# A change to a kernel

A Trainium2 kernel in raw Bass. Each change is traced through the code before it is run; then its result is given, and at the end why.

## The inputs

From the reference program:

~~~python
kernel_name = 'mk_decoder_preln_d1_seqx_r4_10c95d'
~~~

The reference program's inputs, by name, type and shape:

~~~text
x: float32 [16, 128, 512]
ctx_2048: float32 [16, 128, 512]
L0_attn_wq: float32 [2048, 512]
L0_attn_wk: float32 [2048, 512]
L0_attn_wv: float32 [2048, 512]
L0_attn_wo: float32 [512, 2048]
L0_attn_q_norm_w: float32 [128]
L0_attn_k_norm_w: float32 [128]
L0_attn_rope_cos: float32 [512, 64]
L0_attn_rope_sin: float32 [512, 64]
L0_xattn_w: float32 [512]
L0_xattn_u: float32 [512]
L0_ffn_gate_w: float32 [16, 512]
L0_ffn_w1: float32 [16, 704, 512]
L0_ffn_w2: float32 [16, 512, 352]
L0_ffn_shared_w1: float32 [1408, 512]
L0_ffn_shared_w2: float32 [512, 704]
~~~

## The kernel

This version passes the check below. Parts that the changes do not touch are left out, as marked.

~~~python
from contextlib import ExitStack
import concourse.bass as bass
# ... lines 3 to 8 stand in the diff
P = 128
B, T, D = 16, 128, 512
NH, DH = 16, 128
E, TOPK, I = 16, 6, 352
NE = E + 2
KC = D // P
HG = 2
NG = NH // HG
# ... lines 17 to 27 stand in the diff
TERMS = ((0, 0), (0, 1), (1, 0))
def wait(eng, sem, count):
    if not isinstance(count, int) or count > 0:
        eng.wait_ge(sem, count)
# ... lines 32 to 37 stand in the diff
        def sem(name):
            return ctx.enter_context(nc.semaphore(name))
        xres = sb("xres", [P, B, D])
        w_hl = [sb("w_hi", [P, 2, WCOLS], F32R), sb("w_lo", [P, 2, WCOLS], F32R)]
# ... lines 42 to 67 stand in the diff
        kS, oS, a2, e2, e2v, pS, qS, wrst = (seg(n) for n in ("kS", "oS", "a2", "e2", "e2v", "pS", "qS", "wrst"))
        dE, aA, vS = (sb(n, [P, KC * 2, T]) for n in ("dE", "aA", "vS"))
        wcol = sb("wcol", [P, KC])
# ... lines 71 to 92 stand in the diff
            if not isinstance(count, int):
                sites.append(sem_)
                dve.tensor_copy(hold[:, len(sites):len(sites) + 1], hold[:, 0:1])
        def ln_stats(dve, k, b, slot, used=0):
# ... lines 97 to 104 left out
            dve.tensor_scalar(rstd[:, slot, :], mv[:, slot, :, 1], LN_EPS, None, ALU.add).then_inc(var_done, 1)
        def ln_pool(pool, k, slot):
            pool.wait_ge(var_done, k + 1)
            pool.tensor_tensor(rstd[:, slot, :], rstd[:, slot, :], expo[:, 0:2], ALU.pow).then_inc(rstd_done, 1)
# ... lines 109 to 118 stand in the diff
                last = pe.transpose(out[:, c * P:(c + 1) * P], src(c), ident[:, :])
            last.then_inc(done, 1)
        def piece_act(act, even, par, gpar, at):
            act.wait_ge(piece_in[par], 8 * even + 16)
            act.activation(w_hl[0][:, gpar, at], raw[:, par, :], ACT.Copy).then_inc(piece_hi, 1)
        def piece_pool(pool, number, par, gpar, at):
            pool.wait_ge(piece_hi, number + 1)
            pool.tensor_tensor(w_hl[1][:, gpar, at], raw[:, par, :], w_hl[0][:, gpar, at].bitcast(F32),
                               ALU.subtract).then_inc(piece_lo, 1)
# ... lines 128 to 131 left out
        ld_x0, ld_x1, ld_x, ld_c, ld_t, consts = sem("ld_x0"), sem("ld_x1"), sem("ld_x"), sem("ld_c"), sem("ld_t"), sem("consts")
        decay, gate_w = sem("decay"), sem("gate_w")
        xT_in = [sem("xT_in0"), sem("xT_in1")]
        trA, hiA, loA, stA, tabs = sem("trA"), sem("hiA"), sem("loA"), sem("stA"), sem("tabs")
# ... lines 136 to 144 left out
        with nc.Block() as block:
# ... lines 146 to 177 left out
            def _(act):
                def step(q, par, front, mid):
                    if mid:
                        for j in range(2):
                            act.wait_ge(trA, 2 * q + j + 1)
                            if j == 0 and not (isinstance(q, int) and q < 2):
# ... lines 184 to 190 stand in the diff
                normed_pairs(act, step)
                act.wait_ge(ld_c, 48)
                act.activation(gate_hl[:, 0, :, :], gate[:, :, :], ACT.Copy).then_inc(gate_w, 1)
            @block.gpsimd
            def _(pool):
                pool.memset(expo[:, :], -0.5).then_inc(consts, 1)
                pool.memset(ident[:, :], 0.0).then_inc(consts, 1)
                pool.wait_ge(consts, 2)
                pool.affine_select(out=ident[:, :], in_=ident[:, :], compare_op=ALU.not_equal, fill=1.0, base=0,
                                   pattern=[[-1, P]], channel_multiplier=1).then_inc(ident_done, 1)
# ... lines 201 to 210 stand in the diff
                    pool.memset(vE[:, par, 1, :, 128:130].bitcast(F32), 0.0).then_inc(consts, 1)
                def step(q, par, front, mid):
                    if front:
                        ln_pool(pool, q + 1, 0)
                    if mid:
                        for i in range(2):
                            piece_pool(pool, 2 * q + i, i, 0, bass.ds((2 * q + i) * PIECE, PIECE))
# ... lines 218 to 246 left out
            def _(pe):
                pe.wait_ge(ident_done, 1)
                def step(q, par, front, mid):
                    if front:
                        for j in range(2):
                            pe.wait_ge(ln_done, 2 * q + j + 3)
# ... lines 253 to 259 stand in the diff
         mask_done, ms_done, pw_done, rms_done, rot_done) = (sem(n) for n in (
             "qk_done", "s_done", "ot_done", "v_done", "wo_done", "pv_done", "t_done", "sq_done", "th_done",
# ... lines 262 to 264 left out
        S_, OT_, V_, Y_, O_, QT_ = bank[2:8]
        v_in = sem("v_in")
        LN_W, LN_LAST = NQ, 2 * NQ - 1
# ... lines 268 to 271 left out
            def group(base, gp, last):
                with eng.Fori(4, B - 1, 2) as b:
                    s = eng.snap(base + b)
                    step(s, 0, b, base, gp, gp, True, True, True, True)
                    step(s + 1, 1, b + 1, base, gp, gp, True, True, True, True)
                for i in range(3 if last else 4):
                    step(base + B + i, i % 2, i, base + B, 1 - gp, gp if i < 3 else 1 - gp,
                         not last, not last or i < 1, not last or i < 2, True)
# ... lines 280 to 284 left out
        with nc.Block() as block:
            @block.sync
            def _(sp):
                def step(s, par, b, first, fw, bw, front, mid, back, tail):
                    if not front:
                        return
                    if isinstance(s, int) and s == 2:
                        sp.wait_ge(stA, 16 * B)
                    if not (isinstance(s, int) and s < 2):
                        sp.wait_ge(v_done, s - 1)
# ... lines 295 to 300 stand in the diff
            def _(pe):
                def step(s, par, b, first, fw, bw, front, mid, back, tail):
                    if front:
                        if isinstance(b, int) and b == 0:
                            pe.wait_ge(piece_hi, s + B)
# ... lines 306 to 369 left out
            def _(act):
                def step(s, par, b, first, fw, bw, front, mid, back, tail):
# ... lines 372 to 386 left out
                    if mid:
# ... lines 388 to 393 left out
                        wait(act, p_lo, s - 1)
                        act.activation(ex, th, ACT.Exp, scale=CAP).then_inc(ex_done, 1)
# ... lines 396 to 402 stand in the diff
                    if isinstance(s, int) and s == NSTEP_B + 1:
                        dve.wait_ge(acc_done, NSTEP_B - 3)
                        ln_stats(dve, LN_W, 0, 0)
# ... lines 406 to 466 left out
            def _(pool):
                def step(s, par, b, first, fw, bw, front, mid, back, tail):
                    if front:
                        pool.wait_ge(ms_done, s + 1)
                        pool.tensor_tensor(rr[:, :], rr[:, :], expo[:, :], ALU.pow).then_inc(pw_done, 1)
                        wait(pool, th_done, 2 * s - 2)
                        pool.wait_ge(pw_done, s + 1)
                        pool.tensor_tensor(rk[:, par, :], rr[:, HG:4], kscale[:, :], ALU.mult).then_inc(rms_done, 1)
                        piece_pool(pool, s + B, par, 1 - fw, bass.ds(b * PIECE, PIECE))
                    if mid:
                        pool.wait_ge(ex_done, s)
# ... lines 478 to 483 stand in the diff
             sem(n) for n in (
                 "consW", "trK", "kT_in", "o_scan", "d2_done", "e2a_done", "d_done", "emin", "amin", "a2_done",
                 "e2_done", "aA_done", "dE_done", "e2v_done", "ev_done", "pscan", "qscan", "pm_done",
                 "qm_done", "num_done", "den_done", "rec_done", "y_done", "trY", "res_done", "trX", "hiW",
                 "loW", "stW", "lg_done", "lg_in"))
        fT_in = [sem("fT_in0"), sem("fT_in1")]
        g_done, u_done, ht_done, yF_done, tg_done, a1_done, hid_done, hT_hi, hT_lo, added, stored = (
            sem(n) for n in ("g_done", "u_done", "ht_done", "yF_done", "tg_done", "a1_done", "hid_done", "hT_hi",
                             "hT_lo", "added", "stored"))
        PF = B * (NG + 1)
# ... lines 494 to 513 left out
        def hidden_transposes(pe, out):
            for c in range(IC):
                last = pe.transpose(out[:, c * P:(c + 1) * P], hid[:, c * P:(c + 1) * P], ident[:, :])
            last.then_inc(ht_done, 1)
        def gate_out(act, src):
            act.activation(tg, src[:, 0:I], ACT.Tanh, scale=0.5).then_inc(tg_done, 1)
        def hidden_hi(act, src):
            act.activation(hT[:, 0, :], src[:, 0:IP], ACT.Copy).then_inc(hT_hi, 1)
        def hidden_lo(dve, src):
            dve.tensor_tensor(hT[:, 1, :], src[:, 0:IP], hT[:, 0, :].bitcast(F32), ALU.subtract).then_inc(hT_lo, 1)
        def gated(dve, src):
# ... lines 525 to 531 stand in the diff
        def mixed_pairs(eng, step):
            step(-1, True, False, False, False, False, False)
# ... lines 534 to 540 stand in the diff
            step(NQ + 1, False, False, False, True, False, False)
        EARLY = 2 * (NQ - 2)
        def call_front(q):
            return LN_W + (max(2 * q + 1, 0) if isinstance(q, int) else 2 * q + 1)
        def call_back(q):
            return LN_W + (min(2 * q, LN_LAST) if isinstance(q, int) else 2 * q)
        with nc.Block() as block:
# ... lines 548 to 574 left out
            def _(pe):
                def step(q, front, mid, back, routed, tail, rest):
                    s = 2 * q - 4
                    if rest:
                        pe.wait_ge(hid_done, s)
                        hidden_transposes(pe, G0_)
# ... lines 581 to 591 stand in the diff
                        pe.wait_ge(added, s - 1)
                        second(pe, 0, Y0_)
                    if tail:
                        if isinstance(q, int) and q == 2:
# ... lines 596 to 630 left out
            def _(act):
                def step(q, front, mid, back, routed, tail, rest):
# ... lines 633 to 654 left out
                    if rest:
                        act.wait_ge(ht_done, s)
                        hidden_hi(act, G0_)
                    if routed:
                        act.wait_ge(lg_done, 2 * q - 2)
# ... lines 660 to 668 stand in the diff
                            if j == 0 and routed:
                                act.wait_ge(stW, 32 * q - 32)
                            act.activation(stage[:, j, 0, :], bank[4 + j][:, :], ACT.Copy).then_inc(hiW, 1)
# ... lines 672 to 677 left out
                    if tail:
                        for i in range(2):
                            piece_act(act, s + PF, i, 1, bass.ds((s + i) * PIECE, PIECE))
                        act.wait_ge(g_done, s + 1)
                        wait(act, a1_done, s)
# ... lines 683 to 688 stand in the diff
                def step(q, front, mid, back, routed, tail, rest):
                    if mid:
                        pool.wait_ge(o_scan, q + 1)
                        pool.tensor_tensor(a2[:, :, 1:T + 1], oS[:, :, 0:T], oS[:, :, 1:T + 1],
# ... lines 693 to 717 left out
            def _(dve):
# ... lines 719 to 723 left out
                def step(q, front, mid, back, routed, tail, rest):
# ... lines 725 to 785 left out
                    if back:
                        for j in range(2):
                            dve.wait_ge(hiW, 2 * q + j - 1)
                            dve.tensor_tensor(stage[:, j, 1, :], bank[4 + j][:, :], stage[:, j, 0, :].bitcast(F32),
                                              ALU.subtract).then_inc(loW, 1)
                    if mid:
                        dve.wait_ge(rec_done, q + 1)
                        dve.wait_ge(num_done, q + 1)
# ... lines 794 to 803 stand in the diff
            dve.reduce_max(mx[:, :], lg[:, :, :], AX.X).then_inc(mx_done, 1)
            dve.wait_ge(run_done, 1)
            dve.memset(run[:, :, 0:1], 0.0).then_inc(run_done, 1)
# ... lines 807 to 827 left out
            dve.wait_ge(cnt_done, 1)
            dve.tensor_tensor(rank[:, :, :], rank[:, :, :], over(cnt[:, :]), ALU.add).then_inc(left_done, 1)
            dve.wait_ge(left_done, 1)
            dve.scalar_tensor_tensor(out=eq[:, :, :], in0=rank[:, :, :], scalar=TOPK + 0.5, in1=eq[:, :, :],
# ... lines 832 to 896 stand in the diff
                    if front:
# ... lines 898 to 940 stand in the diff
    from concourse.bass_utils import run_bass_kernel_spmd
    a = {k: np.asarray(v) for k, v in inputs.items()}
# ... lines 943 to 962 left out
    weights = np.stack(groups).reshape(len(groups), P, B, PIECE).transpose(0, 2, 1, 3).reshape(-1, P, PIECE)
# ... lines 964 to 984 left out
~~~

## The check

Each version is built for the chip and then run in the instruction-level simulator with its race detector on. The run must end, and the outputs must be finite and agree with the reference within bounds. A version can fail by a data race, a semaphore race, a deadlock, NaN or inf, wrong values, a read of memory that it has not written, or a refusal by the build. The simulator fills memory that was never written with NaN and refuses most reads of bytes that still belong to an earlier tile.

## Change 1, to the kernel above

~~~diff
--- before.py
+++ after.py
@@ -3,6 +3,7 @@
 from concourse import mybir
 F32 = mybir.dt.float32
 F32R = mybir.dt.float32r
+I32 = mybir.dt.int32
 ACT = mybir.ActivationFunctionType
 ALU = mybir.AluOpType
 AX = mybir.AxisListType
@@ -17,11 +18,14 @@
 IP = 384
 IC = IP // P
 NQ = B // 2
+NBLK = (B * T * TOPK + E * (P - 1)) // P
+NTAB = NBLK + 1
+NSH = (NE - E) * B
 WCOLS = KC * 2 * I + IC * D
 PIECE = WCOLS // B
 QK_COLS, V_COLS = KC * 512, KC * 256
 W2_AT = KC * 2 * I
-NSTEP_B, NSTEP_F = NG * B, NE * B
+NSTEP_B = NG * B
 LN_EPS, RMS_EPS = 1e-5, 1e-6
 SCALE, CAP = DH ** -0.5, 50.0
 NEG = -1e38
@@ -32,6 +36,8 @@
 def build(nc, x, ctxT, weights, qw, kw, cos, sin, wkv_w, wkv_u, gateT, out):
     xT_att = nc.dram_tensor("xT_att", (B, P, 2 * D), F32, kind="Internal").ap()
     xT_ffn = nc.dram_tensor("xT_ffn", (B, P, 2 * D), F32, kind="Internal").ap()
+    xg = nc.dram_tensor("xg", (NSTEP_B * P, D), F32, kind="Internal").ap()
+    yg = nc.dram_tensor("yg", (NBLK * P, D), F32, kind="Internal").ap()
     with ExitStack() as ctx:
         def sb(name, shape, dt=F32):
             return ctx.enter_context(nc.sbuf_tensor(name, shape, dt))
@@ -42,26 +48,18 @@
         raw = sb("raw", [P, 2, PIECE])
         xT = sb("xT", [P, 2, 2, D], F32R)
         ident = sb("ident", [P, P])
-        comb = sb("comb", [P, NE, B])
         expo = sb("expo", [P, 4])
         st6 = sb("st6", [P, 2, 2, 6])
         mv = sb("mv", [P, 2, 2, 2])
         rstd = sb("rstd", [P, 2, 2])
         nmean = sb("nmean", [P, 2, 2])
-        xn = sb("xn", [P, 2, 2, D])
         stage = sb("stage", [P, 2, 2, D], F32R)
-        qkT = sb("qkT", [P, 2, 512], F32R)
-        vE = sb("vE", [P, 2, 2, HG, 130], F32R)
-        pT = sb("pT", [P, 2, HG, T], F32R)
-        oT = sb("oT", [P, 2, HG, T], F32R)
         hT = sb("hT", [P, 2, IP], F32R)
-        rope = sb("rope", [P, NH * DH])
         ssq = sb("ssq", [P, 4])
         rr = sb("rr", [P, 4])
         rk = sb("rk", [P, 2, HG])
         rden = sb("rden", [P, HG])
         hold = sb("hold", [P, 32])
-        mask = sb("mask", [P, HG, T])
         kscale = sb("kscale", [P, HG])
         def seg(name):
             return sb(name, [P, KC * 2, T + 1])
@@ -71,22 +69,31 @@
         ucol = sb("ucol", [P, KC])
         gate = sb("gate", [P, KC, E])
         gate_hl = sb("gate_hl", [P, 2, KC, E], F32R)
-        lg, pr, gt, eq, rank, run = (sb(n, [P, B, E]) for n in ("lg", "pr", "gt", "eq", "rank", "run"))
-        m8 = sb("m8", [P, B, 8])
+        lg, pr = sb("lg", [P, B, E]), sb("pr", [P, B, E])
         mx, sm, rsm, cnt = (sb(n, [P, B]) for n in ("mx", "sm", "rsm", "cnt"))
+        early = ctx.enter_context(ExitStack())
+        def sb_early(name, shape, dt=F32):
+            return early.enter_context(nc.sbuf_tensor(name, shape, dt))
+        qkT = sb_early("qkT", [P, 2, 512], F32R)
+        vE = sb_early("vE", [P, 2, 2, HG, 130], F32R)
+        pT = sb_early("pT", [P, 2, HG, T], F32R)
+        oT = sb_early("oT", [P, 2, HG, T], F32R)
+        rope = sb_early("rope", [P, NH * DH])
+        mask = sb_early("mask", [P, HG, T])
+        xn = sb_early("xn", [P, 2, D])
         def flat(t):
             return t[:, :, :].rearrange("p a b -> p (a b)")
         sq, rot = flat(a2)[:, 0:512], flat(e2)[:, 0:512]
         th, ex, on = flat(e2v)[:, 0:256], flat(pS)[:, 0:256], flat(qS)[:, 0:256]
-        tg, a1, hid = rope[:, 0:I], rope[:, I:2 * I], rope[:, 2 * I:2 * I + IP]
         cos_in, sin_in = flat(kS)[:, 0:NH * DH // 2], flat(oS)[:, 0:NH * DH // 2]
+        blank = flat(aA)[:, D:2 * D]
         qw_in, kw_in = flat(dE)[:, 0:DH], flat(aA)[:, 0:DH]
         bank = [ctx.enter_context(nc.psum_tensor(f"bank{i}", [P, 512], F32)) for i in range(8)]
         piece_in = [sem("piece_in0"), sem("piece_in1")]
         piece_hi, piece_lo = sem("piece_hi"), sem("piece_lo")
         stats_done, aggr_done, rstd_done, ln_done = sem("stats_done"), sem("aggr_done"), sem("rstd_done"), sem("ln_done")
         var_done, mean_done, nm_done = sem("var_done"), sem("mean_done"), sem("nm_done")
-        ident_done = sem("ident_done")
+        ident_done, blanked, xg_zero = sem("ident_done"), sem("blanked"), sem("xg_zero")
         sites = []
         def wait_apart(dve, sem_, count):
             wait(dve, sem_, count)
@@ -109,10 +116,10 @@
             pool.wait_ge(mean_done, k + 1)
             pool.wait_ge(rstd_done, k + 1)
             pool.tensor_tensor(nmean[:, slot, :], nmean[:, slot, :], rstd[:, slot, :], ALU.mult).then_inc(nm_done, 1)
-        def ln_norm(act, k, b, slot):
+        def ln_norm(act, k, b, slot, to):
             act.wait_ge(nm_done, k + 1)
             for j in range(2):
-                act.activation(xn[:, slot, j, :], xres[:, b + j, :], ACT.Identity, bias=nmean[:, slot, j:j + 1],
+                act.activation(to[:, j, :], xres[:, b + j, :], ACT.Identity, bias=nmean[:, slot, j:j + 1],
                                scale=rstd[:, slot, j:j + 1]).then_inc(ln_done, 1)
         def transposes(pe, out, src, done):
             for c in range(KC):
@@ -184,7 +191,7 @@
                                 act.wait_ge(stA, 32 * q - 32)
                             act.activation(staging[par][:, j, 0, :], bank[j][:, :], ACT.Copy).then_inc(hiA, 1)
                     if front:
-                        ln_norm(act, q + 1, 2 * q + 2, 0)
+                        ln_norm(act, q + 1, 2 * q + 2, 0, xn)
                     if mid:
                         for i in range(2):
                             piece_act(act, 2 * q, i, 0, bass.ds((2 * q + i) * PIECE, PIECE))
@@ -201,10 +208,10 @@
                 pool.memset(mask[:, :, :], 1.0).then_inc(consts, 1)
                 pool.memset(kscale[:, :], SCALE / CAP).then_inc(consts, 1)
                 pool.memset(hold[:, :], 0.0).then_inc(consts, 1)
+                pool.memset(blank, 0.0).then_inc(blanked, 1)
                 pool.wait_ge(consts, 5)
                 pool.affine_select(out=mask[:, :, :], in_=mask[:, :, :], compare_op=ALU.is_ge, fill=0.0, base=0,
                                    pattern=[[0, HG], [1, T]], channel_multiplier=-1).then_inc(consts, 1)
-                pool.memset(comb[:, 0:NE - E, :], 0.5).then_inc(consts, 1)
                 for par in range(2):
                     pool.memset(vE[:, par, 0, :, 128:129].bitcast(F32), 1.0).then_inc(consts, 1)
                     pool.memset(vE[:, par, 0, :, 129:130].bitcast(F32), 0.0).then_inc(consts, 1)
@@ -253,7 +260,7 @@
                             if mid:
                                 pe.wait_ge(hiA, 2 * q + j + 1)
                                 pe.wait_ge(loA, 2 * q + j + 1)
-                            transposes(pe, bank[j], lambda c: xn[:, 0, j, c * P:(c + 1) * P], trA)
+                            transposes(pe, bank[j], lambda c: xn[:, j, c * P:(c + 1) * P], trA)
                 normed_pairs(pe, step)
         (qk_done, s_done, ot_done, v_done, wo_done, pv_done, t_done, sq_done, th_done, ex_done, oT_hi, p_hi,
          v_hi, qkT_hi, k_out, ss_done, oT_lo, p_lo, v_lo, acc_done, rden_done, on_done, qkT_lo,
@@ -295,6 +302,9 @@
                         sp.dma_start(flat_tile(xT[:, par, :, :]), xT_att[b]).then_inc(xT_in[par], 16)
                     wait(sp, piece_lo, B + s - 1)
                     sp.dma_start(raw[:, par, :], weights[s + B]).then_inc(piece_in[par], 16)
+                    if isinstance(s, int) and s == 0:
+                        sp.wait_ge(blanked, 1)
+                    sp.dma_start(xg[bass.ds(s * P, P), :], blank).then_inc(xg_zero, 16)
                 attention(sp, step)
                 sp.dma_start(vS[:, :, :].rearrange("p a t -> p (a t)"), ctxT[0]).then_inc(v_in, 16)
             @block.tensor
@@ -396,7 +406,6 @@
                         act.wait_ge(mask_done, s)
                         act.activation(pT[:, 0, :, :], heads(ex), ACT.Copy).then_inc(p_hi, 1)
                 attention(act, step)
-                ln_norm(act, LN_W, 0, 0)
             @block.vector
             def _(dve):
                 def step(s, par, b, first, fw, bw, front, mid, back, tail):
@@ -478,6 +487,29 @@
                         pool.tensor_tensor(heads(ex), heads(ex), mask[:, :, :], ALU.mult).then_inc(mask_done, 1)
                 attention(pool, step)
                 ln_pool(pool, LN_W, 0)
+        early.close()
+        xnB = sb("xnB", [P, B, D])
+        tg, a1, hid = sb("tg", [P, I])[:, :], sb("a1", [P, I])[:, :], sb("hid", [P, IP])[:, :]
+        tri, ones = flat(e2)[:, D:D + P], flat(e2)[:, D + P:D + 2 * P]
+        m8 = flat(e2)[:, D + 2 * P:D + 3 * P].rearrange("p (b n) -> p b n", b=B)
+        comb = flat(e2)[:, D + 3 * P:D + 3 * P + TOPK * B].rearrange("p (k b) -> p k b", k=TOPK)
+        slot_i = flat(a2)[:, D + P:D + P + TOPK * B].rearrange("p (k b) -> p k b", k=TOPK).bitcast(I32)
+        at_i = sb("at_i", [1, NTAB], I32)
+        lim_i, lim_f = sb("lim_i", [P, E], I32), sb("lim_f", [P, E])
+        sign = sb("sign", [1, E])
+        nblk, cumb, base = sb("nblk", [P, E]), sb("cumb", [P, E]), sb("base", [P, E])
+        w_at, w_need = (flat(a2)[0:1, D + 224 + h * NTAB:D + 224 + (h + 1) * NTAB].bitcast(I32) for h in range(2))
+        freed = sb("freed", [1, E], I32)
+        def quarter(t, n):
+            return flat(t)[:, n * B * E:(n + 1) * B * E].rearrange("p (x y) -> p x y", y=E)
+        gt, eq, rank, run = (quarter(aA, n) for n in range(4))
+        order, slot, totT, cumT = (quarter(vS, n) for n in range(4))
+        runT, pick0 = quarter(dE, 2), quarter(dE, 3)
+        pick = [pick0, gt]
+        more = rank
+        exp_of, par_of, kept = (
+            flat(t)[0:1, NTAB * E // 2:NTAB * E // 2 + NTAB] for t in (kS, oS, pS))
+        at_f = flat(a2)[0:1, D:D + NTAB]
         (consW, trK, kT_in, o_scan, d2_done, e2a_done, d_done, emin, amin, a2_done, e2_done, aA_done, dE_done,
          e2v_done, ev_done, pscan, qscan, pm_done, qm_done, num_done, den_done, rec_done, y_done, trY,
          res_done, trX, hiW, loW, stW, lg_done, lg_in) = (
@@ -525,7 +557,7 @@
             dve.scalar_tensor_tensor(out=a1, in0=tg, scalar=1.0, in1=src[:, 0:I], op0=ALU.add,
                                      op1=ALU.mult).then_inc(a1_done, 1)
         def hidden(dve, s, src):
-            dve.scalar_tensor_tensor(out=hid[:, 0:I], in0=src[:, 0:I], scalar=flat(comb)[:, bass.ds(s, 1)],
+            dve.scalar_tensor_tensor(out=hid[:, 0:I], in0=src[:, 0:I], scalar=0.5,
                                      in1=a1, op0=ALU.mult, op1=ALU.mult).then_inc(hid_done, 1)
         def add_up(dve, tile, src):
             dve.tensor_tensor(xres[:, tile, :], xres[:, tile, :], src[:, :], ALU.add).then_inc(added, 1)
@@ -534,7 +566,7 @@
             step(0, True, True, False, False, False, False)
             step(1, True, True, True, False, False, False)
             step(2, True, True, True, True, True, False)
-            with eng.Fori(3, NQ - 1) as q:
+            for q in range(3, NQ - 1):
                 step(q, True, True, True, True, True, True)
             step(NQ - 1, False, True, True, True, True, True)
             step(NQ, False, False, True, True, False, True)
@@ -581,11 +613,11 @@
                     if back:
                         for j in range(2):
                             pe.wait_ge(ln_done, 2 * call_back(q) + j + 1)
-                            transposes(pe, bank[4 + j], lambda c: xn[:, 1, j, c * P:(c + 1) * P], trX)
+                            transposes(pe, bank[4 + j], lambda c: xnB[:, 2 * q - 2 + j, c * P:(c + 1) * P], trX)
                     if front:
                         for j in range(2):
                             pe.wait_ge(ln_done, 2 * call_front(q) + j + 1)
-                            transposes(pe, bank[j], lambda c: xn[:, 0, j, c * P:(c + 1) * P], trK)
+                            transposes(pe, bank[j], lambda c: xnB[:, 2 * q + 2 + j, c * P:(c + 1) * P], trK)
                     if rest:
                         pe.wait_ge(hT_hi, s)
                         pe.wait_ge(hT_lo, s)
@@ -660,9 +692,9 @@
                         act.activation(lg[:, :, :].rearrange("p b e -> p (b e)")[:, bass.ds((2 * q - 4) * E, 2 * E)],
                                        bank[6][:, 0:2 * E], ACT.Copy).then_inc(lg_in, 1)
                     if back:
-                        ln_norm(act, call_back(q), 2 * q - 2, 1)
+                        ln_norm(act, call_back(q), 2 * q - 2, 1, xnB[:, 2 * q - 2:2 * q, :])
                     if front and mid:
-                        ln_norm(act, call_front(q), 2 * q + 2, 0)
+                        ln_norm(act, call_front(q), 2 * q + 2, 0, xnB[:, 2 * q + 2:2 * q + 4, :])
                     if back:
                         for j in range(2):
                             act.wait_ge(trX, 2 * q + j - 1)
@@ -683,6 +715,7 @@
                         gate_out(act, G0_)
                         act.wait_ge(ht_done, s + 1)
                         hidden_hi(act, G0_)
+                ln_norm(act, LN_W, 0, 0, xnB[:, 0:2, :])
                 mixed_pairs(act, step)
             @block.gpsimd
             def _(pool):
@@ -794,10 +827,22 @@
                         dve.tensor_tensor(vS[:, :, :], pS[:, :, 0:T], qS[:, :, 0:T], ALU.mult).then_inc(y_done, 1)
                 mixed_pairs(dve, step)
         (mx_done, lgs_done, ex16, sm_done, rs_done, pr_done, m8_done, gt_done, eq_done, cnt_done, run_done,
-         rank_done, left_done, sel_done, selg_done, comb_done) = (
+         rank_done, left_done, sel_done, selg_done) = (
              sem(n) for n in ("mx_done", "lgs_done", "ex16", "sm_done", "rs_done", "pr_done", "m8_done", "gt_done",
-                              "eq_done", "cnt_done", "run_done", "rank_done", "left_done", "sel_done", "selg_done",
-                              "comb_done"))
+                              "eq_done", "cnt_done", "run_done", "rank_done", "left_done", "sel_done", "selg_done"))
+        tables, sums_done, place, pick_done, picked, tab, table_out = (
+            sem(n) for n in ("tables", "sums_done", "place", "pick_done", "picked", "tab", "table_out"))
+        scattered, lo_dve, w_ready, w_hi_pool = sem("scattered"), sem("lo_dve"), sem("w_ready"), sem("w_hi_pool")
+        x_in, y_st = [sem("x_in0"), sem("x_in1")], [sem("y_st0"), sem("y_st1")]
+        trS, xs_hi, xs_lo, y_out = sem("trS"), sem("xs_hi"), sem("xs_lo"), sem("y_out")
+        NGB = 12
+        g_in = [sem(f"g_in{i}") for i in range(NGB)]
+        summed, zeroed = sem("summed"), sem("zeroed")
+        counts = bank[7]
+        held = sb("held", [P, 2])
+        xin = xnB
+        ysb = [flat(a2)[:, 0:D], flat(e2)[:, 0:D]]
+        rows = [flat(t)[:, h * D:(h + 1) * D] for t in (kS, oS, e2v, pS, qS, wrst) for h in range(2)]
         def routing(dve):
             over = lambda t: t.unsqueeze(2).to_broadcast([P, B, E])
             dve.memset(flat(run), 1.0).then_inc(run_done, 1)
@@ -832,65 +877,190 @@
                                      op0=ALU.is_lt, op1=ALU.mult).then_inc(sel_done, 1)
             dve.wait_ge(sel_done, 1)
             dve.tensor_tensor(eq[:, :, :], eq[:, :, :], gt[:, :, :], ALU.add).then_inc(selg_done, 1)
+        def places(dve):
             dve.wait_ge(selg_done, 1)
-            dve.scalar_tensor_tensor(out=comb[:, NE - E:NE, :].rearrange("p e b -> p b e"), in0=eq[:, :, :], scalar=0.5,
-                                     in1=pr[:, :, :], op0=ALU.mult, op1=ALU.mult).then_inc(comb_done, 1)
-        GATE, UP, HT_, YF = bank[0:2], bank[2:4], bank[4], bank[5:7]
-        def experts(eng, step):
-            for b in range(EARLY, B):
-                step(b, b % 2, b, 0, 0, True, b > EARLY, True)
-            step(B, 0, 0, 1, 0, True, True, True)
-            def group(base, gp, last, split, next_split):
-                with eng.Fori(1, B - 2, 2) as b:
-                    s = eng.snap(base + b)
-                    step(s, 1, b, gp, gp, True, True, split)
-                    step(s + 1, 0, b + 1, gp, gp, True, True, split)
-                step(base + B - 1, 1, B - 1, gp, gp, True, True, split)
-                step(base + B, 0, 0, 1 - gp, gp, not last, True, next_split)
-            with eng.Fori(B, NSTEP_F - 5 * B + 1, 2 * B) as base:
-                group(base, 1, False, True, True)
-                group(base + B, 0, False, True, True)
-            group(NSTEP_F - 3 * B, 1, False, True, True)
-            group(NSTEP_F - 2 * B, 0, False, True, False)
-            group(NSTEP_F - B, 1, True, False, False)
+            dve.tensor_tensor_scan(flat(order), flat(run), flat(eq), 0.0, ALU.mult, ALU.add).then_inc(place, 1)
+            dve.wait_ge(sums_done, 1)
+            dve.tensor_copy(totT[:, :, :], counts[:, B * E:2 * B * E].rearrange("p (b e) -> p e b", b=B))\
+                .then_inc(place, 1)
+            dve.wait_ge(place, 1)
+            dve.tensor_tensor(order[:, :, :], order[:, :, :], eq[:, :, :], ALU.mult).then_inc(place, 1)
+            dve.wait_ge(tables, 1)
+            dve.wait_ge(place, 2)
+            dve.tensor_tensor_scan(flat(cumT), flat(runT), flat(totT), 0.0, ALU.mult, ALU.add).then_inc(place, 1)
+            dve.wait_ge(place, 4)
+            dve.tensor_tensor(totT[:, :, :], cumT[:, :, :], totT[:, :, :], ALU.subtract).then_inc(place, 1)
+            dve.wait_ge(tables, 2)
+            dve.tensor_tensor(more[:, :, :], cumT[:, :, B - 1].unsqueeze(2).to_broadcast([P, E, E]),
+                              lim_f[:, :].unsqueeze(1).to_broadcast([P, E, E]), ALU.is_gt).then_inc(place, 1)
+            dve.wait_ge(place, 6)
+            dve.reduce_sum(nblk[:, :], more[:, :, :], AX.X).then_inc(place, 1)
+            dve.wait_ge(place, 7)
+            dve.tensor_tensor_scan(cumb[:, :], ones[:, 0:E], nblk[:, :], 0.0, ALU.mult, ALU.add).then_inc(place, 1)
+            dve.tensor_tensor(slot[:, :, :], totT[:, :, :].rearrange("p e b -> p b e"),
+                              counts[:, 0:B * E].rearrange("p (b e) -> p b e", b=B), ALU.add).then_inc(place, 1)
+            dve.wait_ge(place, 8)
+            dve.tensor_tensor(base[:, :], cumb[:, :], nblk[:, :], ALU.subtract).then_inc(place, 1)
+            dve.wait_ge(place, 10)
+            dve.tensor_scalar(base[:, :], base[:, :], float(P), None, ALU.mult).then_inc(place, 1)
+            dve.wait_ge(place, 11)
+            dve.tensor_tensor(slot[:, :, :], slot[:, :, :], base[:, :].unsqueeze(1).to_broadcast([P, B, E]),
+                              ALU.add).then_inc(place, 1)
+            dve.wait_ge(place, 12)
+            for k in range(TOPK):
+                if k > 1:
+                    dve.wait_ge(picked, k - 1)
+                dve.scalar_tensor_tensor(out=pick[k % 2][:, :, :], in0=order[:, :, :], scalar=k + 1.0,
+                                         in1=slot[:, :, :], op0=ALU.is_equal, op1=ALU.mult).then_inc(pick_done, 1)
+                dve.wait_ge(pick_done, k + 1)
+                dve.reduce_sum((mx, sm)[k % 2][:, :], pick[k % 2][:, :, :], AX.X).then_inc(place, 1)
+                dve.wait_ge(place, 13 + k)
+                dve.tensor_copy(slot_i[:, k, :], (mx, sm)[k % 2][:, :]).then_inc(picked, 1)
+        def shares(dve):
+            for k in range(TOPK):
+                dve.wait_ge(picked, TOPK + max(k - 1, 0))
+                dve.scalar_tensor_tensor(out=pick[k % 2][:, :, :], in0=order[:, :, :], scalar=k + 1.0,
+                                         in1=pr[:, :, :], op0=ALU.is_equal, op1=ALU.mult).then_inc(pick_done, 1)
+                dve.wait_ge(pick_done, TOPK + k + 1)
+                dve.reduce_sum(comb[:, k, :], pick[k % 2][:, :, :], AX.X).then_inc(picked, 1)
+        def block_table(dve):
+            by_e = lambda t: t.unsqueeze(1).to_broadcast([1, NTAB // 2, E])
+            by_i = lambda t: t.unsqueeze(2).to_broadcast([1, NTAB // 2, E])
+            past, past2 = ([flat(t)[0:1, 0:NTAB // 2 * E].rearrange("p (i e) -> p i e", e=E) for t in pair]
+                           for pair in ((kS, oS), (pS, qS)))
+            dve.tensor_scalar(freed[:, :], cumb[0:1, :], float(NSH), None, ALU.add).then_inc(table_out, 1)
+            dve.wait_ge(tables, 5)
+            for h in range(2):
+                part = slice(h * (NTAB // 2), (h + 1) * (NTAB // 2))
+                dve.tensor_tensor(past[h], by_i(at_f[:, part]), by_e(cumb[0:1, :]), ALU.is_ge).then_inc(tab, 1)
+                dve.wait_ge(tab, 4 * h + 1)
+                dve.reduce_sum(exp_of[:, part], past[h], AX.X).then_inc(tab, 1)
+                dve.tensor_tensor(past2[h], past[h], by_e(sign[:, :]), ALU.mult).then_inc(tab, 1)
+                dve.wait_ge(tab, 4 * h + 3)
+                dve.reduce_sum(par_of[:, part], past2[h], AX.X).then_inc(tab, 1)
+            dve.wait_ge(tab, 8)
+            dve.tensor_scalar(w_at, par_of, float(WCOLS), None, ALU.mult).then_inc(table_out, 1)
+            dve.tensor_scalar(kept, exp_of, E - 1.0, None, ALU.min).then_inc(tab, 1)
+            dve.wait_ge(tab, 9)
+            dve.tensor_scalar(w_need, kept, float(B), float(B), ALU.mult, ALU.add).then_inc(table_out, 1)
+        GATE, UP, HT_, YF, TX_ = bank[0:2], bank[2:4], bank[4], bank[5:7], bank[7]
+        PIECES = B
+        def shared(eng, step):
+            for b in range(EARLY, NSH):
+                step(b, b % 2, b % B, b // B, (b - 1) // B, True, b > EARLY)
+            step(NSH, 0, 0, 0, 1, False, True)
+        def sparse(eng, step):
+            step(0, 0, True, True, True, False)
+            with eng.Fori(1, NBLK - 3, 2) as i:
+                step(i, 1, True, True, True, True)
+                step(eng.snap(i + 1), 0, True, True, True, True)
+            step(NBLK - 2, 1, True, True, False, True)
+            step(NBLK - 1, 0, True, False, False, True)
+            step(NBLK, 1, False, False, False, True)
         with nc.Block() as block:
             @block.sync
             def _(sp):
-                def step(s, par, b, fw, bw, front, back, split):
+                def step(s, par, b, fw, bw, front, back):
                     if not front:
                         return
-                    if split:
-                        sp.wait_ge(piece_lo, PF + s - 1)
-                        sp.dma_start(raw[:, par, :], weights[s + PF]).then_inc(piece_in[par], 16)
+                    if s < B:
+                        if s < EARLY + 2:
+                            sp.wait_ge(piece_lo, PF + s - 1)
+                        else:
+                            sp.wait_ge(lo_dve, s - EARLY - 1)
+                    elif s < B + 2:
+                        sp.wait_ge(lo_dve, s - EARLY - 1)
+                    else:
+                        sp.wait_ge(w_ready, s - B - 1)
+                    sp.dma_start(raw[:, par, :], weights[s + PF]).then_inc(piece_in[par], 16)
+                    if s == EARLY:
+                        sp.wait_ge(stW, 16 * B)
                     else:
                         sp.wait_ge(u_done, s - 1)
-                    if isinstance(s, int) and s == EARLY:
-                        sp.wait_ge(stW, 16 * B)
-                    else:
                         sp.dma_start(flat_tile(xT[:, par, :, :]), xT_ffn[b]).then_inc(fT_in[par], 16)
-                experts(sp, step)
+                shared(sp, step)
+                with sp.Fori(PIECES // 2, E * PIECES // 2) as t:
+                    for par in range(2):
+                        sp.wait_ge(w_ready, 2 * t + par - 1)
+                        sp.dma_start(raw[:, par, :], weights[2 * t + (PF + B + par)]).then_inc(piece_in[par], 16)
+                for b in range(B):
+                    sp.wait_ge(summed, TOPK * (b + 1))
+                    sp.dma_start(out[b], xres[:, b, :]).then_inc(stored, 16)
+                sp.wait_ge(stored, 16 * B)
             @block.tensor
             def _(pe):
-                def step(s, par, b, fw, bw, front, back, split):
-                    if front:
-                        if isinstance(b, int) and b == 0:
+                def step(s, par, b, fw, bw, front, back):
+                    if front:
+                        if s == B:
                             pe.wait_ge(piece_hi, s + PF)
-                            pe.wait_ge(piece_lo, s + PF)
+                            pe.wait_ge(piece_lo, EARLY + PF)
+                            pe.wait_ge(lo_dve, B - EARLY)
                         pe.wait_ge(fT_in[par], 8 * (s - par) + 16)
                         first(pe, par, fw, 0, GATE[par], g_done)
                     if back:
                         pe.wait_ge(hid_done, s)
                         hidden_transposes(pe, HT_)
+                    if s == EARLY + 2:
+                        pe.wait_ge(selg_done, 1)
+                        pe.wait_ge(tables, 3)
+                        pe.matmul(counts[:, 0:B * E], tri, flat(eq), start=True, stop=True)
+                        pe.matmul(counts[:, B * E:2 * B * E], ones, flat(eq), start=True, stop=True)\
+                            .then_inc(sums_done, 1)
                     if front:
                         first(pe, par, fw, 1, UP[par], u_done)
                     if back:
                         pe.wait_ge(hT_hi, s)
                         pe.wait_ge(hT_lo, s)
                         second(pe, bw, YF[1 - par])
-                experts(pe, step)
+                shared(pe, step)
+                def transposed(par, done):
+                    transposes(pe, TX_, lambda c: xin[:, par, c * P:(c + 1) * P], done)
+                def first_at(par, at, half_, out_, done):
+                    n = 0
+                    for c in range(KC):
+                        for a, w in TERMS:
+                            last = pe.matmul(out_[:, 0:I], xT[:, par, a, c * P:(c + 1) * P],
+                                             flat(w_hl[w])[:, bass.ds(at + (c * 2 * I + half_ * I), I)],
+                                             start=n == 0, stop=n == 11)
+                            n += 1
+                    last.then_inc(done, 1)
+                def second_at(at, out_):
+                    n = 0
+                    for c in range(IC):
+                        for a, w in TERMS:
+                            last = pe.matmul(out_[:, :], hT[:, a, c * P:(c + 1) * P],
+                                             flat(w_hl[w])[:, bass.ds(at + (W2_AT + c * D), D)],
+                                             start=n == 0, stop=n == 3 * IC - 1)
+                            n += 1
+                    last.then_inc(yF_done, 1)
+                def block_step(i, par, front, nxt, load, back):
+                    if front:
+                        at = pe.value_load(w_at[0:1, bass.ds(i, 1)], min_val=0, max_val=WCOLS)
+                        need = pe.value_load(w_need[0:1, bass.ds(i, 1)], min_val=PIECES, max_val=E * PIECES)
+                        pe.wait_ge(w_ready, need)
+                        pe.wait_ge(xs_hi, i + 1)
+                        pe.wait_ge(xs_lo, i + 1)
+                        first_at(par, at, 0, GATE[par], g_done)
+                    if back:
+                        pe.wait_ge(hid_done, NSH + i)
+                        hidden_transposes(pe, HT_)
+                    if nxt:
+                        pe.wait_ge(x_in[1 - par], 8 * (i + 1 - (1 - par)) + 16)
+                        transposed(1 - par, trS)
+                    if front:
+                        first_at(par, at, 1, UP[par], u_done)
+                    if back:
+                        last_at = pe.value_load(w_at[0:1, bass.ds(i - 1, 1)], min_val=0, max_val=WCOLS)
+                        pe.wait_ge(hT_hi, NSH + i)
+                        pe.wait_ge(hT_lo, NSH + i)
+                        second_at(last_at, YF[1 - par])
+                pe.wait_ge(table_out, 3)
+                pe.wait_ge(x_in[0], 16)
+                transposed(0, trS)
+                sparse(pe, block_step)
             @block.scalar
             def _(act):
-                def step(s, par, b, fw, bw, front, back, split):
+                def step(s, par, b, fw, bw, front, back):
                     if back:
                         act.wait_ge(ht_done, s)
                         hidden_hi(act, HT_)
@@ -898,43 +1068,150 @@
                         act.wait_ge(g_done, s + 1)
                         wait(act, a1_done, s)
                         gate_out(act, GATE[par])
-                    if front and split:
                         act.wait_ge(u_done, s + 1)
                         piece_act(act, s + PF - par, par, 1 - fw, bass.ds(b * PIECE, PIECE))
                 act.wait_ge(lgs_done, 1)
                 act.activation(pr[:, :, :], lg[:, :, :], ACT.Exp).then_inc(ex16, 1)
-                experts(act, step)
+                shared(act, step)
+                def load(i, par):
+                    act.dma_start(xin[:, par, :], xg[bass.ds(i * P, P), :]).then_inc(x_in[par], 16)
+                def split_hi(par):
+                    act.activation(xT[:, par, 0, :], TX_[:, :], ACT.Copy).then_inc(xs_hi, 1)
+                def block_step(i, par, front, nxt, load_, back):
+                    if back:
+                        act.wait_ge(ht_done, NSH + i)
+                        hidden_hi(act, HT_)
+                    if front:
+                        act.wait_ge(g_done, NSH + i + 1)
+                        act.wait_ge(a1_done, NSH + i)
+                        gate_out(act, GATE[par])
+                    if load_:
+                        act.wait_ge(trS, i + 1)
+                        load(i + 2, par)
+                    if nxt:
+                        act.wait_ge(trS, i + 2)
+                        split_hi(1 - par)
+                    if back:
+                        act.wait_ge(yF_done, NSH + i)
+                        if not (isinstance(i, int) and i < 3):
+                            act.wait_ge(y_st[1 - par], 8 * (i - 1 - (1 - par)))
+                        act.activation(ysb[1 - par], YF[1 - par][:, :], ACT.Copy).then_inc(y_out, 1)
+                        act.wait_ge(y_out, i)
+                        act.dma_start(yg[bass.ds((i - 1) * P, P), :], ysb[1 - par]).then_inc(y_st[1 - par], 16)
+                act.wait_ge(scattered, 16 * TOPK * B)
+                act.wait_ge(u_done, NSH)
+                for par in range(2):
+                    load(par, par)
+                act.wait_ge(trS, 1)
+                split_hi(0)
+                sparse(act, block_step)
             @block.gpsimd
             def _(pool):
-                def step(s, par, b, fw, bw, front, back, split):
-                    if front and split:
-                        piece_pool(pool, s + PF, par, 1 - fw, bass.ds(b * PIECE, PIECE))
-                experts(pool, step)
-                with pool.Fori(0, B) as b:
-                    pool.wait_ge(added, b + NSTEP_F - B + 1)
-                    pool.dma_start(out[b], xres[:, b, :]).then_inc(stored, 16)
-                pool.wait_ge(stored, 16 * B)
+                pool.memset(flat(runT), 1.0).then_inc(zeroed, 1)
+                pool.memset(ones, 1.0).then_inc(zeroed, 1)
+                pool.iota(lim_i[:, :], [[P, E]], base=0, channel_multiplier=0).then_inc(zeroed, 1)
+                pool.iota(at_i[:, :], [[1, NTAB]], base=0, channel_multiplier=0).then_inc(zeroed, 1)
+                pool.memset(sign[:, :], 1.0).then_inc(zeroed, 1)
+                pool.wait_ge(zeroed, 5)
+                pool.memset(runT[:, :, 0:1], 0.0).then_inc(tables, 1)
+                pool.tensor_copy(lim_f[:, :], lim_i[:, :]).then_inc(tables, 1)
+                pool.affine_select(out=tri, in_=ones, compare_op=ALU.is_ge, fill=0.0, base=-1,
+                                   pattern=[[1, P]], channel_multiplier=-1).then_inc(tables, 1)
+                pool.memset(sign[:, :].rearrange("p (e two) -> p e two", two=2)[:, :, 1], -1.0).then_inc(tables, 1)
+                pool.tensor_copy(at_f, at_i[:, :]).then_inc(tables, 1)
+                pool.wait_ge(xg_zero, 16 * NSTEP_B)
+                for k in range(TOPK):
+                    pool.wait_ge(picked, k + 1)
+                    for b in range(B):
+                        pool.indirect_dma_start(out=xg[:, :], out_offset=bass.IndirectOffsetOnAxis(
+                            ap=slot_i[:, k, b:b + 1], axis=0), in_=xnB[:, b, :], in_offset=None)\
+                            .then_inc(scattered, 16)
+                pool.wait_ge(w_ready, PIECES)
+                pool.wait_ge(table_out, 1)
+                pool.memset(held[:, :], 0.0).then_inc(zeroed, 1)
+                pool.wait_ge(zeroed, 6)
+                for e in range(1, E):
+                    if e == 1:
+                        pool.wait_ge(yF_done, NSH)
+                    else:
+                        pool.wait_ge(yF_done, pool.value_load(freed[0:1, e - 2:e - 1], min_val=NSH, max_val=NSH + NBLK))
+                    pool.tensor_tensor(held[:, :], held[:, :], held[:, :], ALU.mult).then_inc(zeroed, 1)
+                    for c in range(PIECES):
+                        t = e * PIECES + c
+                        at = slice(c * PIECE, (c + 1) * PIECE)
+                        pool.wait_ge(piece_in[c % 2], 8 * (PF + B + t - c % 2) + 16)
+                        pool.tensor_copy(w_hl[0][:, e % 2, at], raw[:, c % 2, :]).then_inc(w_hi_pool, 1)
+                        pool.wait_ge(w_hi_pool, t - PIECES + 1)
+                        pool.tensor_tensor(w_hl[1][:, e % 2, at], raw[:, c % 2, :],
+                                           w_hl[0][:, e % 2, at].bitcast(F32), ALU.subtract).then_inc(w_ready, 1)
+                pool.wait_ge(y_st[0], 16 * ((NBLK + 1) // 2))
+                pool.wait_ge(y_st[1], 16 * (NBLK // 2))
+                for b in range(B):
+                    for k in range(TOPK):
+                        n = b * TOPK + k
+                        if n >= NGB:
+                            pool.wait_ge(summed, n - NGB + 1)
+                        pool.indirect_dma_start(out=rows[n % NGB], out_offset=None, in_=yg[:, :],
+                                                in_offset=bass.IndirectOffsetOnAxis(ap=slot_i[:, k, b:b + 1], axis=0))\
+                            .then_inc(g_in[n % NGB], 16)
             @block.vector
             def _(dve):
-                routing(dve)
-                def step(s, par, b, fw, bw, front, back, split):
+                def piece_dve(s, par, gpar, b):
+                    dve.wait_ge(piece_hi, PF + s + 1)
+                    dve.tensor_tensor(w_hl[1][:, gpar, b * PIECE:(b + 1) * PIECE], raw[:, par, :],
+                                      w_hl[0][:, gpar, b * PIECE:(b + 1) * PIECE].bitcast(F32),
+                                      ALU.subtract).then_inc(lo_dve if s < B else w_ready, 1)
+                def step(s, par, b, fw, bw, front, back):
                     if back:
                         dve.wait_ge(hT_hi, s)
                         hidden_lo(dve, HT_)
                     if front:
                         dve.wait_ge(tg_done, s + 1)
                         gated(dve, GATE[par])
-                        if isinstance(s, int) and s == B:
-                            dve.wait_ge(comb_done, 1)
                         dve.wait_ge(u_done, s + 1)
                         dve.wait_ge(a1_done, s + 1)
                         wait(dve, ht_done, s)
                         hidden(dve, s, UP[par])
+                    if s == EARLY + 2:
+                        places(dve)
+                    if s == EARLY + 4:
+                        shares(dve)
+                    if s == EARLY + 6:
+                        block_table(dve)
                     if back:
                         dve.wait_ge(yF_done, s)
-                        bb = b - 1 if not isinstance(b, int) else (b - 1) % B
-                        add_up(dve, bb, YF[1 - par])
-                experts(dve, step)
+                        add_up(dve, (s - 1) % B, YF[1 - par])
+                    if front:
+                        piece_dve(s, par, 1 - fw, b)
+                routing(dve)
+                shared(dve, step)
+                def split_lo(par):
+                    dve.tensor_tensor(xT[:, par, 1, :], TX_[:, :], xT[:, par, 0, :].bitcast(F32),
+                                      ALU.subtract).then_inc(xs_lo, 1)
+                def block_step(i, par, front, nxt, load_, back):
+                    if back:
+                        dve.wait_ge(hT_hi, NSH + i)
+                        hidden_lo(dve, HT_)
+                    if nxt:
+                        dve.wait_ge(xs_hi, i + 2)
+                        split_lo(1 - par)
+                    if front:
+                        dve.wait_ge(tg_done, NSH + i + 1)
+                        gated(dve, GATE[par])
+                        dve.wait_ge(u_done, NSH + i + 1)
+                        dve.wait_ge(a1_done, NSH + i + 1)
+                        dve.wait_ge(ht_done, NSH + i)
+                        hidden(dve, i, UP[par])
+                dve.wait_ge(xs_hi, 1)
+                split_lo(0)
+                sparse(dve, block_step)
+                for b in range(B):
+                    for k in range(TOPK):
+                        n = b * TOPK + k
+                        dve.wait_ge(g_in[n % NGB], 16 * (n // NGB) + 16)
+                        wait(dve, summed, n if k else 0)
+                        dve.scalar_tensor_tensor(out=xres[:, b, :], in0=rows[n % NGB], scalar=comb[:, k, b:b + 1],
+                                                 in1=xres[:, b, :], op0=ALU.mult, op1=ALU.add).then_inc(summed, 1)
 def kernel(**inputs):
     import numpy as np
     import concourse.bacc as bacc
~~~

### Trace

1. The hunks, in order:
   - Constants and DRAM: `NBLK`, `NTAB`, `NSH`, and internal `xg` and `yg`.
   - Early tiles: `qkT`, `vE`, `pT`, `oT`, `rope`, `mask` and a smaller `xn` move to the stack `early`.
   - Aliases and semaphores: `blank` is the upper half of `aA`; `blanked` and `xg_zero` are new.
   - Norm: `ln_norm` gains a destination.
   - Phase A: `blank` is set, and the `comb` memset with its `consts` count goes.
   - Attention: SP clears `xg`; the last `ln_norm` moves to the mixer block.
   - After `early.close()`: `xnB`, `tg`, `a1`, `hid`, the table tiles, and views in `a2`, `e2`, `aA`, `vS`, `dE`, `kS`, `oS`, `pS`.
   - Mixer: `for q in range(3, NQ - 1)` replaces the Fori; `xnB` is indexed by tile.
   - Last block: dense experts become shared experts, scatter, 111 sparse blocks and gather.

2. Constants. (12288 + 2032) // 128 = 111, so NTAB = 112 and NSH = 32. `sparse` runs step 0, then i = 1, 3, ..., 107 with i + 1, up to 108, then 109, 110, 111. Parities are 1, 0, 1 at the end, as written. `xg` has 128 × 128 rows, more than 111 × 128.

3. Space, in bytes per partition.
   - xres 32768, weights 69632, raw 2176, xT 8192, ident 512, stage 8192, hT 3072.
   - segments 33024, dE/aA/vS 12288, gates 768, lg/pr 2048, remaining small tiles 656. Sum 173328.
   - Early peak: + 25664 = 198992.
   - Late: xnB 32768, tg and a1 2816, hid 1536, tables 896, held 8. Sum 211352.
   The Trainium skill gives about 208 KiB usable on trn2. About 1,500 bytes remain, enough for rounding of the small tiles, if no left-out line allocates more.

4. Views. `a2` has 1032 columns: at_f 512–624, slot_i 640–736, w_at 736–848, w_need 848–960, ysb 0–512. `e2`: tri 512–640, ones 640–768, m8 768–896, comb 896–992. `past` takes 0–896 and exp_of/par_of/kept 896–1008. None overlap while live.

5. Is every `hid` column written? `hidden` writes `hid[:, 0:I]`, and `hidden_transposes` reads all 384. Formerly 352–384 lay in `rope`. Now `hid` lies at about 208912, past every early tile, so the pad needs its own write. The mixer's setup (719–723) and the pool lines (693–717) are left out, and a fill of the pad may stand there; this cannot be decided from the print.

6. Norm tiles. Front pair q transposes `xnB[:, 2q+2+j]`. The first ACT call fills 0:2, and q = 0..6 fill 2..15. Back q = 1..8 overwrites 0..15 with the FFN norm. At q = 1 tiles 0 and 1 were transposed at step -1, whose result ACT and DVE consume earlier. The Python loop makes `wait_apart` drop its spacer copies, which it adds only for non-integer counts.

7. `blank`. SP issues `sp.dma_start(xg[bass.ds(s * P, P), :], blank).then_inc(xg_zero, 16)` 128 times. Does anything wait before the mixer writes `aA`? The only wait is `pool.wait_ge(xg_zero, 16 * NSTEP_B)` in the last block. The last clear is issued at s = 127, and attention then runs steps 128–131 before its block ends. The mixer writes `aA` only after that block. By time the clears are long over. By semaphore no order is printed, and the skill says completion is not FIFO per issuing engine. Whether the block's end or the detector's view of one queue covers this is not shown. This remains an open race risk.

8. Routing tables. `place` counts: order 1, totT 2, masked order 3, cumT 4, totT 5, more 6, nblk 7, cumb 8, slot 9, base 10, base×128 11, slot 12. Each wait names its last producer. The k loop uses 13 + k and alternates mx/sm; `picked >= k - 1` guards reuse. `tri` keeps j > p, an exclusive prefix. PE waits `selg_done` and `tables` 3 at s = 14, before UP of 14, which DVE needs before `places`; no cycle.

9. Shared pieces. SP at s = 14 waits lo_dve 1 (piece 12 done), at 17 lo_dve 4, at 18 w_ready 1. At s = 16 PE waits piece_lo 156 and lo_dve 4: 12 + 4 pieces. Steps 16–31 fill group 0 with routed expert 0, giving w_ready 16. SP then loads 2t + par = 16..255, up to weights[415], the end of 26 groups.

10. Expert reuse. Pool waits `yF_done` 32 for e = 1, then `freed[e-2]` = 32 + cumb[e-2]. Block n's second product raises yF_done to 33 + n, so it matches. Could PE wait for expert e before finishing e - 2? Only if expert e - 1 had no token, as second(i - 1) follows first(i). With 12288 assignments over 16 experts that is improbable. Padding blocks get kept 15, need 256, and a group no longer being written.

11. Sparse buffers. Block n waits x_in 8(n - p) + 16, and the reload follows trS n + 1. PE rewrites TX_ after xs_hi and xs_lo i + 1. xT reuse is closed through hid_done and ht_done. For YF, ACT's copy of block i - 3 precedes its hidden_hi of step i. At i = 1, hT_lo 33 follows DVE's add_up of s = 31 and 32. ysb waits 8(i - 1 - p): at i = 3, p = 0 that is 16, block 0's store.

12. Scatter and gather. ACT's loads wait scattered 1536 before overwriting xnB tiles 0 and 1. The gather waits 16 × 56 and 16 × 55, which is 111 stores. Row n waits summed n - 11; output b waits 6(b + 1). The final sums chain through `wait(dve, summed, n if k else 0)`.

13. Removed `consts` increment: the total falls from 13 to 12. The printed waits ask 2 and 5, both reached earlier. The `held` product repeats on Pool, but waits on later Pool increments lie between.

14. Weighing. The riskiest new access is the mixer's write of `aA` against the clears reading `blank`, with the hid pad next; no printed line proves either a failure. Every traced count, table and buffer in the new block closes, and the space fits. The forecast is a narrow pass; should it fail, the unordered read of `blank` is the likeliest cause.

Verdict before the run: it passes the check (chance of passing: 55 in 100).

### Result

The version failed with a data race.

~~~text
RaceCondition: Single-core race (core 0)
WRITE(aA) without proper synchronization with prior op READ(aA) that updates xg_zero to 2048, but this WRITE only waited on xg_zero >= 2032. The prior op is SDMA packets on HWDGE queue of SP (qSPDynamicHW) engines 0,1,2,3,4,5,6,7,8,9,10,11,12,13,14,15 (#425 on engine 0).
Prior Instruction I-1082 :  SP DMACopy out=[dt.float32@xg_set:R[SP_tmp_1080][[512, 128], [1, 512]], R64[SP_bcreg1_lo:SP_bcreg1_hi]] in=[dt.float32@aA_set+512:[[1024, 128], [1, 512]], R64[SP_bcreg1_lo:SP_bcreg1_hi]] queue=qSPDynamicHW mode=Copy oob_is_err=True cce_op=AluOpType.bypass single_packet=False ant_dge_precooked=True  update:S[xg_zero]+=16
Current Instruction I-5879 : ACT Activation wait:S[d_done]>=4 out=[dt.float32@aA_set:[[1024, 128], [1, 1024]]] in=[dt.float32@dE_set:[[1024, 128], [1, 1024]], 0, 1, 0] func=ActivationFunctionType.Relu  update:S[amin]++1
~~~

## Trying a fix

Step 7 found this fault. The 2048 belongs to the 128th clear, which reads `blank` in `aA`; the mixer's ACT `Relu` writes `aA` with only 2032, or 127 clears, covered. ACT must wait for all 16 × 128 counts before its mixer steps.

~~~diff
--- before.py
+++ after.py
@@ -717,4 +717,5 @@
                         hidden_hi(act, G0_)
                 ln_norm(act, LN_W, 0, 0, xnB[:, 0:2, :])
+                act.wait_ge(xg_zero, 16 * NSTEP_B)
                 mixed_pairs(act, step)
             @block.gpsimd
~~~

The full count of 2048 means that every clear has finished reading `blank`, and the wait stands ahead of all ACT mixer steps. SP issues the clears in the attention block without needing ACT's mixer, so a deadlock is unlikely. No space or count changes. The main risk is a fault that the race hid: columns 352 to 384 of the new `hid` have no printed write. Chance of passing: 62 in 100.

The patched version passed the check.

The run confirms the cause and cures the fault: ACT's mixer steps now follow all of the clears (not run on a chip). The wait comes before the first ACT mixer step, which is earlier than the first write of `aA` needs. The same wait on SP after `attention(sp, step)` would serve only if ACT's write is ordered after it. The feared `hid` pad caused no failure; the run does not show what fills it.

## Why change 1 failed

Rule, from the Trainium skill: the full completion count shows that a DMA has landed, and the issuing queue gives no FIFO completion. Within one ring a later packet's write does follow an earlier packet's read, so the last weights load likely covered all clears but the final one, which is issued after it. Before the change no printed DMA read this half of the buffer.

On a chip the reported pair harms no output: clear 127 fills `xg` rows 16256 to 16383, while scatter slots and block loads stay below 111 × 128 = 14208. Lost zeros there are never read. The missing order is real, but only the checker suffers.

The trace in hindsight. Step 7 found the right pair and even the right trip: "The last clear is issued at s = 127". It then argued "By time the clears are long over", which orders nothing, and left open whether "the block's end or the detector's view of one queue covers this". Step 14 called that "a narrow pass".

The printed code gave no support for a pass here. `xg_zero` is a new semaphore whose one printed wait is Pool's in the last block, and the clear is the last DMA of its step, so no `piece_in` wait of the attention block covers the final one. SP leaving a block says nothing of a DMA that it issued and has not waited for. Step 7's "steps 128–131" is wrong, though harmless: `range(3 if last else 4)` ends the last group at step 130.

It also missed that the rows of clear 127 are never read. The `hid` pad of step 5 has no new write in the patched version, which passed, so it caused no failure there.

To carry over. When a change adds DMAs that read a buffer reused later, look for something that orders the first overwrite after the last read. That can be a wait on their full count, the last one included, or on the full count of a later DMA that writes through every ring they use. A wait on a load issued before the last DMA does not cover it, nor does elapsed time.
